# A change to a kernel

A Trainium2 kernel in raw Bass. Each change is traced through the code before it is run; then its result is given, and at the end why.

## The inputs

From the reference program:

~~~python
kernel_name = 'mk_flamingo_gated_d1_seqx_r4_1e13eb'
~~~

The reference program's inputs, by name, type and shape:

~~~text
x: float32 [2, 1024, 256]
ctx_1024: float32 [2, 77, 256]
g_xattn: float32 [1]
g_ffn: float32 [1]
L0_xattn_Wq: float32 [256, 512]
L0_xattn_Wk: float32 [256, 512]
L0_xattn_Wv: float32 [256, 512]
L0_xattn_Wo: float32 [512, 256]
L0_xattn_bo: float32 [256]
L0_ffn_w1: float32 [1024, 256]
L0_ffn_b1: float32 [1024]
L0_ffn_w2: float32 [256, 1024]
L0_ffn_b2: float32 [256]
~~~

## The kernel

This version passes the check below. Parts that the changes do not touch are left out, as marked.

~~~python
from contextlib import ExitStack
import concourse.bass as bass
from concourse import mybir
ALU = mybir.AluOpType
ACT = mybir.ActivationFunctionType
AX = mybir.AxisListType
F32 = mybir.dt.float32
BF16 = mybir.dt.bfloat16
F32R = mybir.dt.float32r
I8 = mybir.dt.int8
P = 128
B, N, D = 2, 1024, 256
M = 77
H, HD = 8, 64
INNER = H * HD
F = 1024
DK = D // P
PAIRS = H // 2
HALF = H // 2 * M
HM = H * M
MP = 2 * M
MW = 80
VW = 2 * MW
HMP = H * MW
MC = HMP // P
FC = F // P
TB = N // P
TILES = B * TB
TP = TILES // 2
# ... lines 30 to 44 stand in the diff
    out_v = out.rearrange("b (p t) d -> p b t d", p=P)
    with ExitStack() as stack:
        def sb(name, shape, dt=F32):
            return stack.enter_context(nc.sbuf_tensor(name, shape, dt))
        def ps(name, shape):
            return stack.enter_context(nc.psum_tensor(name, shape, F32))
        def sem(name):
            return stack.enter_context(nc.semaphore(name))
        x_sb = sb("x_sb", [P, TILES, D])
        ctx_sb = sb("ctx_sb", [M, B, D])
        wq_sb = sb("wq_sb", [P, DK, INNER])
        wk_sb = sb("wk_sb", [P, DK, INNER])
        wv_sb = sb("wv_sb", [P, DK, INNER])
# ... lines 58 to 71 stand in the diff
        kz = sb("kz", [P, B, PAIRS, MP])
        vz = sb("vz", [P, B, PAIRS, VW])
        a_sb = sb("a_sb", [P, 2, B, DK, HM], F32R)
        u_sb = sb("u_sb", [P, 2, B * MC, D], F32R)
        full = sb("full", [P, HM])
        w1q = sb("w1q", [P, FC, D], I8)
        w2q = sb("w2q", [P, DK, F], I8)
        w1T = sb("w1T", [P, DK, F], BF16)
        w2T = sb("w2T", [P, FC, D], BF16)
        b1q = sb("b1q", [P, FC], I8)
        b1z = sb("b1z", [P, FC])
        b2q = sb("b2q", [P, D], I8)
        b2_gated = sb("b2_gated", [P, D])
# ... lines 85 to 90 left out
        xn = sb("xn", [P, 2, D])
        xT = sb("xT", [P, 2, 2, DK, P], F32R)
        mx = sb("mx", [P, 2, H])
        probs = sb("probs", [P, 2, HMP])
        den = sb("den", [P, 2, H])
        rden = sb("rden", [P, 2, H])
        pT = sb("pT", [P, 2, 2, HMP], F32R)
# ... lines 98 to 102 left out
        yq = sb("yq", [P, 2, D], I8)
# ... lines 104 to 107 left out
        tr_ps = ps("tr_ps", [P, 1024])
        h_ps = ps("h_ps", [P, 2, 512])
        of_ps = ps("of_ps", [P, 2, 512])
        pT_ps = tr_ps[:, 0:HMP]
        xT_ps = tr_ps[:, HMP:HMP + D]
        attn_ps = of_ps[:, 0, 0:D]
        yT_ps = of_ps[:, 0, D:D + P // 2]
        ffn_ps = of_ps[:, 1, 0:D]
        wT_ps = of_ps[:, 1, :]
        tr_banks = tr_ps[:, :].rearrange("p (a m) -> p a m", a=2)
        sc_v = sc_ps[:, :, 0:HALF].rearrange("p a (h m) -> p a h m", m=M)
        yT_last = {TILES - 2: sc_ps[:, 0, 0:P // 2], TILES - 1: sc_ps[:, 1, 0:P // 2]}
        ffn_last = {TILES - 5: of_ps[:, 0, 0:D], TILES - 4: tr_ps[:, 0:D], TILES - 3: tr_ps[:, 512:512 + D],
                    TILES - 2: sc_ps[:, 0, 0:D], TILES - 1: sc_ps[:, 1, 0:D]}
        def yT_of(T):
            return yT_last[T] if T in yT_last else yT_ps
# ... lines 124 to 133 stand in the diff
                   (1, 0): h_ps[:, :, 0:HALF], (1, 1): h_ps[:, :, 0:HALF]}
        def a_of(b, c, part):
            return a_sb[:, part, b, c, :].rearrange("p (a m) -> p a m", a=2)
        def u_of(b, n, part):
# ... lines 138 to 156 stand in the diff
        st1_done, mv1_ready, ve1_ready, rstd1_ready = (sem(n) for n in (
            "st1_done", "mv1_ready", "ve1_ready", "rstd1_ready"))
        copied, copied_low = sem("copied"), sem("copied_low")
        xn_ready, xT_psum, xT_high, xT_ready = sem("xn_ready"), sem("xT_psum"), sem("xT_high"), sem("xT_ready")
        scores_ready, max_ready, centered, exp_done = sem("scores_ready"), sem("max_ready"), sem("centered"), sem("exp_done")
        den_ready, rden_ready, probs_ready = sem("den_ready"), sem("rden_ready"), sem("probs_ready")
        pT_psum, pT_high, pT_low = sem("pT_psum"), sem("pT_high"), sem("pT_low")
        attn_psum, x1_ready = sem("attn_psum"), sem("x1_ready")
        st2_done, mv2_ready, ve2_ready, rstd2_ready = (sem(n) for n in (
            "st2_done", "mv2_ready", "ve2_ready", "rstd2_ready"))
        yq_ready, yT_psum, x2T_ready = sem("yq_ready"), sem("yT_psum"), sem("x2T_ready")
        hid_psum, hid_rounded, hid_ready = sem("hid_psum"), sem("hid_rounded"), sem("hid_ready")
        hid_rounded_dve, hid_ready_dve = sem("hid_rounded_dve"), sem("hid_ready_dve")
        bias_added = sem("bias_added")
        ffn_psum, result_ready, stored = sem("ffn_psum"), sem("result_ready"), sem("stored")
        block = stack.enter_context(nc.Block())
        def live(T):
            return 0 <= T < TILES
# ... lines 175 to 197 stand in the diff
                sp.wait_ge(result_ready, 2 * p + 2)
                sp.dma_start(out_v[:, b, t:t + 2, :], x_sb[:, 2 * p:2 * p + 2, :]).then_inc(stored, 16)
            for T in range(TILES - 2, TILES):
                sp.wait_ge(result_ready, T + 1)
                sp.dma_start(out_v[:, T // TB, T % TB, :], x_sb[:, T, :]).then_inc(stored, 16)
            sp.wait_ge(stored, 16 * (TP + 1))
# ... lines 204 to 223 stand in the diff
                nc.gpsimd.tensor_tensor(rstd1[:, t], ve1[:, t], mhalf[:, 0:end - first], ALU.pow).then_inc(rstd1_ready, end - first)
            def normalise_first(T):
                pool.wait_ge(rstd1_ready, T + 1)
                if T >= 2:
                    pool.wait_ge(xT_psum, T - 1)
                nc.gpsimd.tensor_scalar(xn[:, T % 2, :], x_sb[:, T, :], nm1[:, T:T + 1], rstd1[:, T:T + 1],
                                        ALU.add, ALU.mult).then_inc(xn_ready, 1)
            def softmax_scale(T):
                pool.wait_ge(rden_ready, T + 1)
                nc.gpsimd.tensor_tensor(probs_v(T), probs_v(T), rden[:, T % 2, :].unsqueeze(2).to_broadcast([P, H, M]),
                                        ALU.mult).then_inc(probs_ready, 1)
            def normalise_second(T):
# ... lines 236 to 241 left out
                pool.wait_ge(rstd2_ready, T + 1)
                if T >= 2:
                    pool.wait_ge(yT_psum, T - 1)
                nc.gpsimd.tensor_scalar(yq[:, i, :], x_sb[:, T, :], nm2[:, i, 0:1], rstd2[:, i, 0:1],
                                        ALU.add, ALU.mult).then_inc(yq_ready, 1)
            def a_low(c, n):
                pool.wait_ge(copied, n)
                nc.gpsimd.tensor_tensor(a_sb[:, 1, 1, c, :], full[:, :], a_sb[:, 0, 1, c, :].bitcast(F32),
                                        ALU.subtract).then_inc(copied_low, 1)
            def u_low(n):
# ... lines 252 to 257 stand in the diff
                c = 4 * half + 2 * n
                nc.gpsimd.tensor_copy(hid[:, p, c:c + 2, :, :].rearrange("p c i r -> p (c i r)"),
                                      hid_q[:, (2 * k + n) % 4, :]).then_inc(hid_ready, 1)
            def hidden_bias():
                pool.wait_ge(b1_in, 16)
                nc.gpsimd.tensor_scalar(b1q[:, :], b1_sb[:, :], WQ, 1.0, ALU.mult, ALU.mult).then_inc(b1_step, 1)
                pool.wait_ge(b1_step, 1)
                nc.gpsimd.tensor_scalar(b1z[:, :], b1q[:, :], AQ / WQ, 1.0, ALU.mult, ALU.mult).then_inc(b1_ready, 1)
            def output_bias():
                pool.wait_ge(b2_in, 16)
                nc.gpsimd.tensor_scalar(b2q[:, :], b2_sb[:, :], WQ, 1.0, ALU.mult, ALU.mult).then_inc(b2_step, 1)
                pool.wait_ge(b2_step, 1)
                pool.wait_ge(tg_ready, 1)
                nc.gpsimd.tensor_scalar(b2_gated[:, :], b2q[:, :], 1.0 / WQ, tg[:, 1:2], ALU.mult, ALU.mult).then_inc(b2_ready, 1)
            def add_bias(T):
                if T == 0:
                    pool.wait_ge(b2_ready, 1)
                pool.wait_ge(yq_ready, T + 1)
                nc.gpsimd.tensor_tensor(x_sb[:, T, :], x_sb[:, T, :], b2_gated[:, :], ALU.add).then_inc(bias_added, 1)
            rstd_first(0, 2)
            normalise_first(0)
            normalise_first(1)
# ... lines 280 to 291 stand in the diff
                if live(s + 1):
                    softmax_scale(s + 1)
                if s in (0, 1):
# ... lines 295 to 309 stand in the diff
            normalise_second(TILES - 1)
            hidden_widen(K_LAST + 1, 0)
            add_bias(TILES - 1)
            hidden_widen(K_LAST + 2, 0)
            hidden_widen(K_LAST + 3, 0)
        @block.scalar
        def _(act):
            def xT_copy(T):
                act.wait_ge(xT_psum, T + 1)
                nc.scalar.copy(xT[:, T % 2, 0, :, :].rearrange("p c n -> p (c n)"), xT_ps).then_inc(xT_high, 1)
            def exponentials(T):
                act.wait_ge(centered, T + 1)
                nc.scalar.activation(probs_v(T), probs_v(T), ACT.Exp, scale=SCALE).then_inc(exp_done, 1)
# ... lines 323 to 325 left out
            def u_copy(b, n):
                act.wait_ge(u_psum, 3 * b + n + 1)
                nc.scalar.copy(u_of(b, n, 0), u_banks[b, n]).then_inc(u_high, 1)
# ... lines 329 to 331 left out
            def hidden_round(k, n):
# ... lines 333 to 340 left out
                for c in range(2):
                    chunk = 4 * half + 2 * n + c
                    ins = nc.scalar.activation(hid_q[:, (2 * k + n) % 4, D * c:D * c + D], h_ps[:, n, D * c:D * c + D],
                                               ACT.Relu, bias=b1z[:, chunk:chunk + 1])
                ins.then_inc(hid_rounded, 1)
# ... lines 346 to 349 left out
            def round_weights(w_in, w_sb, w_q, done):
                act.wait_ge(w_in, 16)
                src, dst = w_sb[:, :, :].rearrange("p a b -> p (a b)"), w_q[:, :, :].rearrange("p a b -> p (a b)")
                for h in range(2):
                    nc.scalar.activation(dst[:, 1024 * h:1024 * h + 1024], src[:, 1024 * h:1024 * h + 1024], ACT.Copy,
                                         scale=WQ).then_inc(done, 1)
            def w1T_copy():
                act.wait_ge(wT_psum, 1)
                src = wT_ps.bitcast(I8).rearrange("p (n c) -> p c n", c=DK)
                for c in range(DK):
                    nc.scalar.activation(w1T[:, c, :], src[:, c, :], ACT.Copy, scale=1 / WQ).then_inc(w1T_ready, 1)
            def w2T_copy():
                act.wait_ge(wT_psum, 2)
                src = wT_ps.bitcast(I8).rearrange("p (q n e) -> p e q n", q=4, e=2)
                dst = w2T[:, :, :].rearrange("p (q e) n -> p e q n", e=2)
                for e in range(2):
                    nc.scalar.activation(dst[:, e, :, :], src[:, e, :, :], ACT.Copy, scale=1 / (WQ * AQ)).then_inc(w2T_ready, 1)
            act.wait_ge(ctxT_psum, 1)
            nc.scalar.copy(ctxT[:, :, :].rearrange("p c n -> p (c n)"), sc_ps[:, 0, 0:DK * MP]).then_inc(ctxT_ready, 1)
            act.wait_ge(kz_zero, 1)
            act.wait_ge(k_psum, 1)
            for q in range(2):
                nc.scalar.copy(head_blocks(kz, 0, q), pair_bank(0, q)).then_inc(k01_ready, 1)
            for j in range(2):
                act.wait_ge(wqT_psum, j + 1)
                nc.scalar.copy(wqT[:, 2 * j:2 * j + 2, :].rearrange("p c n -> p (c n)"), h_ps[:, j, :]).then_inc(wqT_ready, 1)
            a_copy(0, 0)
            a_copy(0, 1)
            act.wait_ge(xT_psum, 2)
            nc.scalar.copy(xT[:, :, 0, :, :].rearrange("p i c n -> p i (c n)"),
                           h_ps[:, 0, :].rearrange("p (i n) -> p i n", i=2)).then_inc(xT_high, 2)
            act.wait_ge(vz_zero, 1)
# ... lines 382 to 404 stand in the diff
                    round_weights(w1_in, w1_sb, w1q, w1_rounded)
                if s == 1:
                    a_copy(1, 1)
# ... lines 408 to 421 stand in the diff
                if s >= 2:
                    rowsT_second(s - 2)
                if s >= 4:
# ... lines 425 to 431 stand in the diff
            rowsT_second(TILES - 2)
            hidden_round(K_LAST + 1, 0)
            rowsT_second(TILES - 1)
            hidden_round(K_LAST + 2, 0)
# ... lines 436 to 451 stand in the diff
                    dve.wait_ge(st1_done, T + 1)
                    nc.vector.bn_aggr(mv1[:, T, :], st1[:, T, :]).then_inc(mv1_ready, 1)
            def center(T):
                i = T % 2
                dve.wait_ge(scores_ready, T + 1)
                nc.vector.tensor_reduce(mx[:, i, :].rearrange("p (a h) -> p a h", a=2), sc_v, AX.X,
                                        ALU.max).then_inc(max_ready, 1)
                dve.wait_ge(max_ready, T + 1)
                if T >= 2:
                    dve.wait_ge(pT_psum, T - 1)
                nc.vector.tensor_tensor(probs_v(T).rearrange("p (a h) m -> p a h m", a=2), sc_v,
                                        mx[:, i, :].rearrange("p (a h) -> p a h", a=2).unsqueeze(3)
                                        .to_broadcast([P, 2, H // 2, M]), ALU.subtract).then_inc(centered, 1)
# ... lines 465 to 471 left out
            def a_low(b, c):
                dve.wait_ge(a_high, DK * b + c + 1)
                nc.vector.tensor_tensor(a_of(b, c, 1), a_banks[b, c], a_of(b, c, 0).bitcast(F32), ALU.subtract).then_inc(a_ready, 1)
            def u_low(b, n):
                dve.wait_ge(u_high, 3 * b + n + 1)
                nc.vector.tensor_tensor(u_of(b, n, 1), u_banks[b, n], u_of(b, n, 0).bitcast(F32), ALU.subtract).then_inc(u_ready, 1)
            def rowsT_low(T):
                i = T % 2
                dve.wait_ge(xT_high, T + 1)
                nc.vector.tensor_tensor(xT[:, i, 1, :, :].rearrange("p c n -> p (c n)"), xT_ps,
                                        xT[:, i, 0, :, :].rearrange("p c n -> p (c n)").bitcast(F32),
                                        ALU.subtract).then_inc(xT_ready, 1)
            def probsT_low(T):
                dve.wait_ge(pT_high, T + 1)
                if live(T + 3):
                    dve.wait_ge(xT_high, T + 4)
                nc.vector.tensor_tensor(pT[:, T % 2, 1, :], pT_ps, pT[:, T % 2, 0, :].bitcast(F32),
                                        ALU.subtract).then_inc(pT_low, 1)
            def residual(T):
                dve.wait_ge(attn_psum, T + 1)
                nc.vector.scalar_tensor_tensor(out=x_sb[:, T, :], in0=attn_ps, scalar=tg[:, 0:1], in1=x_sb[:, T, :],
                                               op0=ALU.mult, op1=ALU.add).then_inc(x1_ready, 1)
            def stats_second(T):
                dve.wait_ge(x1_ready, T + 1)
                nc.vector.bn_stats(st2[:, T % 2, :], x_sb[:, T, :]).then_inc(st2_done, 1)
                dve.wait_ge(st2_done, T + 1)
                nc.vector.bn_aggr(mv2[:, T % 2, :], st2[:, T % 2, :]).then_inc(mv2_ready, 1)
            def result(T):
                dve.wait_ge(bias_added, T + 1)
                dve.wait_ge(ffn_psum, T + 1)
                nc.vector.scalar_tensor_tensor(out=x_sb[:, T, :], in0=ffn_of(T), scalar=tg[:, 1:2], in1=x_sb[:, T, :],
                                               op0=ALU.mult, op1=ALU.add).then_inc(result_ready, 1)
            def hidden_round(k):
# ... lines 505 to 509 left out
                for c in range(2):
                    chunk = 4 * (k % 2) + 2 + c
                    ins = nc.vector.tensor_scalar(hid_q[:, (2 * k + 1) % 4, D * c:D * c + D], h_ps[:, 1, D * c:D * c + D],
                                                  b1z[:, chunk:chunk + 1], 0.0, ALU.add, ALU.max)
                ins.then_inc(hid_rounded_dve, 1)
            def hidden_widen(k, n):
                if k == K_LAST:
                    dve.wait_ge(hid_rounded, 2 * k + n + 1)
                else:
                    dve.wait_ge(hid_rounded_dve, k - K_LAST)
                c = 4 * (k % 2) + 2 * n
                nc.vector.tensor_copy(hid[:, k // 2, c:c + 2, :, :].rearrange("p c i r -> p (c i r)"),
                                      hid_q[:, (2 * k + n) % 4, :]).then_inc(hid_ready_dve, 1)
            dve.wait_ge(kz_zero, 1)
            dve.wait_ge(k_psum, 2)
# ... lines 525 to 533 stand in the diff
                                    xT[:, :, 0, :, :].rearrange("p i c n -> p i (c n)").bitcast(F32),
                                    ALU.subtract).then_inc(xT_ready, 2)
            dve.wait_ge(v_psum, 2)
            dve.wait_ge(vz_zero, 1)
# ... lines 538 to 571 stand in the diff
            stats_second(TILES - 1)
            hidden_widen(K_LAST, 0)
            result(TILES - 6)
            hidden_widen(K_LAST, 1)
            hidden_round(K_LAST + 1)
            hidden_widen(K_LAST + 1, 1)
            result(TILES - 5)
            hidden_round(K_LAST + 2)
            hidden_widen(K_LAST + 2, 1)
            result(TILES - 4)
            hidden_round(K_LAST + 3)
            hidden_widen(K_LAST + 3, 1)
            for T in range(TILES - 3, TILES):
# ... lines 585 to 593 stand in the diff
                    for c in range(DK):
                        ins = nc.tensor.matmul(tr_ps[:, at:at + MP], w[:, c, P * j:P * j + P], ctxT[:, c, :],
                                               start=(c == 0), stop=(c == DK - 1))
                ins.then_inc(done, 1)
            def score_weights(b, c):
                for j in range(PAIRS):
                    at = MP * (j % 2)
                    ins = nc.tensor.matmul(a_banks[b, c][:, j // 2, at:at + MP], wqT[:, j, P * c:P * c + P], kz[:, b, j, :],
                                           start=True, stop=True)
                    if (b, c, j) == (0, 0, 1):
# ... lines 604 to 619 stand in the diff
                pe.wait_ge(xn_ready, T + 1)
                pe.wait_ge(xT_ready, T)
                if T >= 4:
                    probsT_read(T - 4)
                for c in range(DK):
                    ins = nc.tensor.transpose(xT_ps[:, P * c:P * c + P], xn[:, T % 2, P * c:P * c + P], ident[:, :])
                ins.then_inc(xT_psum, 1)
            def scores(T):
                pe.wait_ge(xT_high, T + 1)
                if T >= 1:
                    pe.wait_ge(centered, T)
                if T == TB:
                    pe.wait_ge(copied_low, DK)
                for p, q in PARTS:
                    if p == 1:
                        pe.wait_ge(xT_ready, T + 1)
                    for c in range(DK):
                        for a in range(2):
                            first, last = (c, p, q) == (0, *PARTS[0]), (c, p, q) == (DK - 1, *PARTS[-1])
                            ins = nc.tensor.matmul(sc_ps[:, a, 0:HALF], xT[:, T % 2, p, c, :],
                                                   a_sb[:, q, T // TB, c, HALF * a:HALF * a + HALF], start=first, stop=last)
                ins.then_inc(scores_ready, 1)
            def probsT(T):
                pe.wait_ge(probs_ready, T + 1)
                if T > 0:
                    probsT_read(T - 1)
                else:
                    pe.wait_ge(pad_set, 6)
                pe.wait_ge(xT_ready, min(T + 3, TILES))
                for c in range(MC):
                    ins = nc.tensor.transpose(pT_ps[:, P * c:P * c + P], probs[:, T % 2, P * c:P * c + P], ident[:, :])
                ins.then_inc(pT_psum, 1)
            def attend(T):
                pe.wait_ge(pT_high, T + 1)
                if T > 0:
                    pe.wait_ge(x1_ready, T)
                if T > 1:
# ... lines 657 to 664 stand in the diff
                        pe.wait_ge(pT_low, T + 1)
                    for c in range(MC):
                        first, last = (c, p, q) == (0, *PARTS[0]), (c, p, q) == (MC - 1, *PARTS[-1])
                        ins = nc.tensor.matmul(attn_ps, pT[:, T % 2, p, P * c:P * c + P], u_sb[:, q, MC * (T // TB) + c, :],
                                               start=first, stop=last)
                ins.then_inc(attn_psum, 1)
            def quantisedT(T):
                pe.wait_ge(yq_ready, T + 1)
                pe.wait_ge(x1_ready, min(T + 2, TILES))
                ins = nc.tensor.transpose(yT_of(T).bitcast(BF16), yq[:, T % 2, :].bitcast(BF16), ident_b[:, :])
                ins.then_inc(yT_psum, 1)
            def hidden(k):
                p, half = k // 2, k % 2
                pe.wait_ge(x2T_ready, 2 * p + 2)
                if k == 0:
                    pe.wait_ge(w1T_ready, 2)
                    pe.wait_ge(u_ready, 4)
                    pe.wait_ge(copied, 3)
                for n in range(2):
# ... lines 684 to 687 left out
                    for c in range(2):
                        chunk = 4 * half + 2 * n + c
                        for d in range(DK):
                            ins = nc.tensor.matmul(h_ps[:, n, D * c:D * c + D], w1T[:, d, P * chunk:P * chunk + P],
                                                   x2T[:, p, d, :, :].rearrange("p i r -> p (i r)"),
                                                   start=(d == 0), stop=(d == DK - 1))
                    ins.then_inc(hid_psum, 1)
            def ffn_half(T, half):
                p, i = T // 2, T % 2
                k = 2 * p + half
                if k < K_LAST:
                    pe.wait_ge(hid_ready, 2 * k + 2)
                else:
                    pe.wait_ge(hid_ready_dve, k - K_LAST + 2)
                if k > K_LAST:
                    pe.wait_ge(hid_ready, K_LAST + k)
                for c in range(4 * half, 4 * half + 4):
                    ins = nc.tensor.matmul(ffn_of(T), hid[:, p, c, i, :], w2T[:, c, :], start=(c == 0), stop=(c == FC - 1))
                if half == 1:
# ... lines 707 to 713 stand in the diff
                ffn_half(T, 1)
            def weights1T():
                pe.wait_ge(w1_rounded, 2)
                pe.wait_ge(u_ready, 3)
                pe.wait_ge(consts, 1)
                for n in range(FC):
                    ins = nc.tensor.transpose(wT_ps.bitcast(BF16)[:, P * n:P * n + P], w1q[:, n, :].bitcast(BF16), ident_b[:, :])
# ... lines 721 to 735 stand in the diff
                for b in range(B):
# ... lines 737 to 746 stand in the diff
                for c in range(DK):
                    ins = nc.tensor.transpose(h_ps[:, j // 2, D * (j % 2) + P * c:D * (j % 2) + P * c + P],
                                              wq_sb[:, c, P * j:P * j + P], ident[:, :])
                if j % 2:
                    ins.then_inc(wqT_psum, 1)
            pe.wait_ge(wqT_ready, 1)
            pe.wait_ge(k01_ready, 2)
            score_weights(0, 0)
            score_weights(0, 1)
            pe.wait_ge(wv_in, 16)
            keysT(wv_sb, v_psum, (0, 1))
            for T in range(2):
                pe.wait_ge(xn_ready, T + 1)
                for c in range(DK):
                    ins = nc.tensor.transpose(h_ps[:, 0, D * T + P * c:D * T + P * c + P], xn[:, T, P * c:P * c + P], ident[:, :])
                ins.then_inc(xT_psum, 1)
# ... lines 763 to 799 stand in the diff
                    ffn_out(s - 6)
                if live(s + 2):
                    scores(s + 2)
                attend(s)
            hidden(K_LAST)
            quantisedT(TILES - 2)
            ffn_out(TILES - 6)
            pe.wait_ge(x1_ready, TILES)
            ffn_half(TILES - 5, 0)
# ... lines 809 to 822 left out
def kernel(**inputs):
# ... lines 824 to 829 left out
    for name in _INS:
        a = _np.ascontiguousarray(inputs[name])
        arrays[f"in_{name}_dram"] = a
        args.append(nc.dram_tensor(f"in_{name}_dram", a.shape, _mybir.dt.from_np(a.dtype), kind="ExternalInput").ap())
    for i, (shape, dtype) in enumerate(_OUTS):
        dt = _mybir.dt.from_np(_np.dtype(dtype))
        args.append(nc.dram_tensor(f"out_{i}_dram", shape, dt, kind="ExternalOutput").ap())
# ... lines 837 to 840 left out
~~~

## The check

Each version is built for the chip and then run in the instruction-level simulator with its race detector on. The run must end, and the outputs must be finite and agree with the reference within bounds. A version can fail by a data race, a semaphore race, a deadlock, NaN or inf, wrong values, a read of memory that it has not written, or a refusal by the build. The simulator fills memory that was never written with NaN and refuses most reads of bytes that still belong to an earlier tile. The race detector takes semaphore waits and drains, with what follows from them, as order. Queue order serves between TensorE's matmuls and transposes, except in the row-tile case below; on another engine it does not order a compute instruction's write after an earlier compute instruction's read, whatever the distance. It also counts as data races, when nothing orders them, two engines on one PSUM bank and 32-partition quadrant, reads included; two matmuls from different row tiles of one tiling mode into one bank and quadrant; and two Pool instructions in which different Q7 cores both read or both write the same 16 partitions, the cores being counted from each operand's start partition. A wait on an engine's compute instruction covers its earlier compute instructions. Most reads of SBUF or PSUM bytes last written under another tensor's name are refused, padding included.

## Change 1, to the kernel above

~~~diff
--- before.py
+++ after.py
@@ -30,15 +30,12 @@
 SCALE = float(HD) ** -0.5
 EPS = 1e-5
 AQ, WQ = 16.0, 64.0
-WARM = (5, 2)
-FIRST_OF = (0, 2, 4, 8, 12)
+WARM = 6
+FIRST_OF = (0, 2, 4, 6, 8, 12)
 K_LAST = TILES - 4
-assert M < MW and HMP % P == 0 and VW % 32 == 0
-U_PIECES = ((0, 0, 128, 0, 0),
-            (1, 0, 32, 0, 128), (1, 32, 32, 1, 0), (1, 64, 64, 1, 32),
-            (2, 0, 64, 1, 96), (2, 64, 64, 2, 0),
-            (3, 0, 64, 2, 64), (3, 64, 32, 2, 128), (3, 96, 32, 3, 0),
-            (4, 0, 128, 3, 32))
+HEAD0 = 1
+WIN = 32
+assert HEAD0 + M <= MW and HMP % P == 0 and VW % WIN == 0 and P % WIN == 0
 PARTS = ((0, 0), (0, 1), (1, 0))
 def flamingo_kernel(nc, x, ctx_in, g_xattn, g_ffn, wq, wk, wv, wo, bo, w1, b1, w2, b2, out):
     x_v = x.rearrange("b (p t) d -> p b t d", p=P)
@@ -58,14 +55,12 @@
         wo_sb = sb("wo_sb", [P, PAIRS, D])
         w1_sb = sb("w1_sb", [P, FC, D])
         w2_sb = sb("w2_sb", [P, DK, F])
-        bo_pad = sb("bo_pad", [P, D])
+        bo_sb = sb("bo_sb", [1, D])
         g_sb = sb("g_sb", [P, 2])
         b1_sb = sb("b1_sb", [P, FC])
         b2_sb = sb("b2_sb", [P, D])
         ident = sb("ident", [P, P])
         ident_b = sb("ident_b", [P, P], BF16)
-        bo_at = sb("bo_at", [P, P])
-        warm = sb("warm", [P, 512], BF16)
         mhalf = sb("mhalf", [P, 4])
         ctxT = sb("ctxT", [P, DK, MP])
         wqT = sb("wqT", [P, PAIRS, D])
@@ -124,10 +119,10 @@
         def ffn_of(T):
             return ffn_last[T] if T in ffn_last else ffn_ps
         def head_blocks(z, j, q):
-            at = q * (z.shape[3] // 2)
+            at = q * (z.shape[3] // 2) + (HEAD0 if z.shape[3] == VW else 0)
             return z[HD * q:HD * q + HD, :, 2 * j:2 * j + 2, at:at + M].rearrange("p b c m -> p c b m")
         def probs_v(T):
-            return probs[:, T % 2, :].rearrange("p (h m) -> p h m", m=MW)[:, :, 0:M]
+            return probs[:, T % 2, :].rearrange("p (h m) -> p h m", m=MW)[:, :, HEAD0:HEAD0 + M]
         def pair_bank(j, q):
             return tr_ps[HD * q:HD * q + HD, 512 * j:512 * j + 2 * MP].rearrange("p (c b m) -> p c b m", c=2, b=B)
         a_banks = {(0, 0): sc_ps[:, :, 0:HALF], (0, 1): of_ps[:, :, 0:HALF],
@@ -138,19 +133,20 @@
             return u_sb[:, part, MC * b + 2 * n:MC * b + min(2 * n + 2, MC), :].rearrange("p c n -> p (c n)")
         u_banks = {(0, 0): h_ps[:, 0, :], (0, 1): h_ps[:, 1, :], (0, 2): ffn_ps,
                    (1, 0): h_ps[:, 0, :], (1, 1): h_ps[:, 1, :], (1, 2): ffn_ps}
-        x_in = [sem(f"x_in{j}") for j in range(4)]
+        x_in = [sem(f"x_in{j}") for j in range(5)]
         ctx_in_sb = sem("ctx_in_sb")
-        wk_in, wq_in, wv_in, wo_in, w1_in, w2_in = (sem(n) for n in ("wk_in", "wq_in", "wv_in", "wo_in", "w1_in", "w2_in"))
+        wk_in = [sem(f"wk_in{j}") for j in range(2)]
+        wq_in, wv_in, wo_in, w1_in, w2_in = (sem(n) for n in ("wq_in", "wv_in", "wo_in", "w1_in", "w2_in"))
         g_in, bo_in, b1_in, b2_in = sem("g_in"), sem("bo_in"), sem("b1_in"), sem("b2_in")
-        warm_set, zeroed, ident_set, consts, kz_zero, vz_zero, pad_set = (sem(n) for n in (
-            "warm_set", "zeroed", "ident_set", "consts", "kz_zero", "vz_zero", "pad_set"))
+        zeroed, ident_set, consts, kz_zero, vz_zero, pad_set = (sem(n) for n in (
+            "zeroed", "ident_set", "consts", "kz_zero", "vz_zero", "pad_set"))
         ctxT_psum, ctxT_ready = sem("ctxT_psum"), sem("ctxT_ready")
         k_psum, k01_ready, k23_ready = sem("k_psum"), sem("k01_ready"), sem("k23_ready")
         wqT_psum, wqT_ready = sem("wqT_psum"), sem("wqT_ready")
         a_psum, a_high, a_ready = sem("a_psum"), sem("a_high"), sem("a_ready")
         v_psum, v01_ready, v23_ready = sem("v_psum"), sem("v01_ready"), sem("v23_ready")
         u_psum, u_high, u_ready = sem("u_psum"), sem("u_high"), sem("u_ready")
-        tg_ready = sem("tg_ready")
+        tg_ready, bo_high, bo_rows = sem("tg_ready"), sem("bo_high"), sem("bo_rows")
         w1_rounded, w2_rounded, wT_psum, w1T_ready, w2T_ready = (sem(n) for n in (
             "w1_rounded", "w2_rounded", "wT_psum", "w1T_ready", "w2T_ready"))
         b1_step, b1_ready, b2_step, b2_ready = sem("b1_step"), sem("b1_ready"), sem("b2_step"), sem("b2_ready")
@@ -175,23 +171,26 @@
         @block.sync
         def _(sp):
             sp.dma_start(ctx_sb[:, :, :], ctx_in.rearrange("b m d -> m b d")).then_inc(ctx_in_sb, 16)
-            sp.dma_start(wk_sb[:, :, :], wk.rearrange("(c p) n -> p c n", p=P)).then_inc(wk_in, 16)
+            for j in range(2):
+                at = INNER // 2 * j
+                sp.dma_start(wk_sb[:, :, at:at + INNER // 2],
+                             wk[:, at:at + INNER // 2].rearrange("(c p) n -> p c n", p=P)).then_inc(wk_in[j], 16)
             sp.dma_start(wq_sb[:, :, :], wq.rearrange("(c p) n -> p c n", p=P)).then_inc(wq_in, 16)
             sp.dma_start(x_sb[:, 0:2, :], x_v[:, 0, 0:2, :]).then_inc(x_in[0], 16)
             sp.dma_start(wv_sb[:, :, :], wv.rearrange("(c p) n -> p c n", p=P)).then_inc(wv_in, 16)
             sp.dma_start(x_sb[:, 2:4, :], x_v[:, 0, 2:4, :]).then_inc(x_in[1], 16)
+            sp.dma_start(x_sb[:, 4:6, :], x_v[:, 0, 4:6, :]).then_inc(x_in[2], 16)
             sp.dma_start(wo_sb[:, :, :], wo.rearrange("(c p) n -> p c n", p=P)).then_inc(wo_in, 16)
+            sp.dma_start(bo_sb[:, :], bo.rearrange("(a n) -> a n", a=1)).then_inc(bo_in, 16)
             sp.dma_start(g_sb[:, 0:1], g_xattn.rearrange("(a n) -> a n", a=1).to_broadcast([P, 1])).then_inc(g_in, 16)
             sp.dma_start(g_sb[:, 1:2], g_ffn.rearrange("(a n) -> a n", a=1).to_broadcast([P, 1])).then_inc(g_in, 16)
+            sp.dma_start(w1_sb[:, :, :].rearrange("p (q e) d -> p q e d", e=2),
+                         w1.rearrange("(q p e) d -> p q e d", p=P, e=2)).then_inc(w1_in, 16)
+            sp.dma_start(x_sb[:, 6:8, :], x_v[:, 0, 6:8, :]).then_inc(x_in[3], 16)
             sp.dma_start(b1_sb[:, :].rearrange("p (q e) -> p q e", e=2),
                          b1.rearrange("(q p e) -> p q e", p=P, e=2)).then_inc(b1_in, 16)
             sp.dma_start(b2_sb[:, :], b2.rearrange("(a n) -> a n", a=1).to_broadcast([P, D])).then_inc(b2_in, 16)
-            sp.wait_ge(consts, 3)
-            sp.dma_start(bo_pad[0:1, :], bo.rearrange("(a n) -> a n", a=1)).then_inc(bo_in, 16)
-            sp.dma_start(x_sb[:, 4:8, :], x_v[:, 0, 4:8, :]).then_inc(x_in[2], 16)
-            sp.dma_start(w1_sb[:, :, :].rearrange("p (q e) d -> p q e d", e=2),
-                         w1.rearrange("(q p e) d -> p q e d", p=P, e=2)).then_inc(w1_in, 16)
-            sp.dma_start(x_sb[:, 8:16, :], x_v[:, 1, :, :]).then_inc(x_in[3], 16)
+            sp.dma_start(x_sb[:, 8:16, :], x_v[:, 1, :, :]).then_inc(x_in[4], 16)
             sp.dma_start(w2_sb[:, :, :], w2.rearrange("(c p) n -> p c n", p=P)).then_inc(w2_in, 16)
             for p in range(TP - 1):
                 b, t = 2 * p // TB, 2 * p % TB
@@ -204,20 +203,17 @@
         @block.gpsimd
         def _(pool):
             nc.gpsimd.memset(ident[:, :], 0.0).then_inc(zeroed, 1)
-            nc.gpsimd.memset(bo_at[:, :], 0.0).then_inc(zeroed, 1)
-            pool.wait_ge(zeroed, 2)
+            pool.wait_ge(zeroed, 1)
             nc.gpsimd.affine_select(out=ident[:, :], in_=ident[:, :], compare_op=ALU.not_equal, fill=1.0, base=0,
                                     pattern=[[-1, P]], channel_multiplier=1).then_inc(ident_set, 1)
             pool.wait_ge(ident_set, 1)
             nc.gpsimd.tensor_copy(ident_b[:, :], ident[:, :]).then_inc(consts, 1)
-            nc.gpsimd.memset(bo_at[0:1, M:M + 1], 1.0).then_inc(consts, 1)
-            nc.gpsimd.memset(bo_pad[:, :], 0.0).then_inc(consts, 1)
             nc.gpsimd.memset(mhalf[:, :], -0.5).then_inc(consts, 1)
             def rstd_first(first, end):
                 t = slice(first, end)
                 pool.wait_ge(mv1_ready, end)
                 if first == 0:
-                    pool.wait_ge(consts, 4)
+                    pool.wait_ge(consts, 2)
                 nc.gpsimd.tensor_scalar(ve1[:, t], mv1[:, t, 1], EPS, 1.0, ALU.add, ALU.mult).then_inc(ve1_ready, 1)
                 nc.gpsimd.tensor_scalar(nm1[:, t], mv1[:, t, 0], -1.0, 1.0, ALU.mult, ALU.mult).then_inc(ve1_ready, 1)
                 pool.wait_ge(ve1_ready, 2 * len([T for T in FIRST_OF if T <= first]))
@@ -252,6 +248,17 @@
                 pool.wait_ge(copied, 3)
                 nc.gpsimd.tensor_tensor(u_of(1, n, 1), full[:, 0:2 * D], u_of(1, n, 0).bitcast(F32),
                                         ALU.subtract).then_inc(copied_low, 1)
+            def bias_rows():
+                pool.wait_ge(bo_in, 16)
+                pool.wait_ge(u_ready, 1)
+                nc.gpsimd.tensor_copy(u_sb[0:1, 0, 0, :], bo_sb[:, :]).then_inc(bo_high, 1)
+                pool.wait_ge(bo_high, 1)
+                nc.gpsimd.tensor_tensor(u_sb[0:1, 1, 0, :], bo_sb[:, :], u_sb[0:1, 0, 0, :].bitcast(F32),
+                                        ALU.subtract).then_inc(bo_rows, 1)
+            def bias_rows_again():
+                pool.wait_ge(bo_rows, 1)
+                pool.wait_ge(u_ready, 4)
+                nc.gpsimd.tensor_copy(u_sb[0:1, :, MC, :], u_sb[0:1, :, 0, :].bitcast(F32)).then_inc(bo_rows, 1)
             def hidden_widen(k, n):
                 p, half = k // 2, k % 2
                 pool.wait_ge(hid_rounded, 2 * k + 1 + n if k <= K_LAST else K_LAST + k + 2)
@@ -280,12 +287,18 @@
             rstd_first(2, 4)
             normalise_first(2)
             normalise_first(3)
-            rstd_first(4, 8)
+            rstd_first(4, 6)
+            normalise_first(4)
             softmax_scale(0)
+            bias_rows()
+            hidden_bias()
+            output_bias()
             for s in range(TILES):
                 if s == 2:
+                    rstd_first(6, 8)
+                if s == 4:
                     rstd_first(8, 12)
-                if live(s + 4):
+                if live(s + 4) and s > 0:
                     normalise_first(s + 4)
                 if live(s - 1):
                     normalise_second(s - 1)
@@ -295,15 +308,12 @@
                     a_low(s, s + 1)
                 if s == 3:
                     u_low(1)
-                if s == 2:
-                    hidden_bias()
-                    output_bias()
+                if s == 5:
+                    bias_rows_again()
                 if s >= 4:
                     hidden_widen(s - 4, 0)
                     hidden_widen(s - 4, 1)
-                if s == 2:
-                    add_bias(0)
-                if live(s - 1) and s >= 2:
+                if live(s - 1):
                     add_bias(s - 1)
                 if s == 6:
                     rstd_first(12, 16)
@@ -382,23 +392,22 @@
             act.wait_ge(v_psum, 1)
             for q in range(2):
                 nc.scalar.copy(head_blocks(vz, 0, q), pair_bank(0, q)).then_inc(v01_ready, 1)
+            xT_copy(2)
+            u_copy(0, 0)
+            exponentials(0)
+            u_copy(0, 1)
+            u_copy(0, 2)
             act.wait_ge(g_in, 32)
             nc.scalar.activation(tg[:, :], g_sb[:, :], ACT.Tanh).then_inc(tg_ready, 1)
-            exponentials(0)
-            u_copy(0, 0)
-            xT_copy(2)
-            u_copy(0, 1)
-            u_copy(0, 2)
             for s in range(TILES):
                 if s == 0:
                     pT_copy(0)
-                    xT_copy(3)
                 if live(s + 1):
                     exponentials(s + 1)
                 if s > 0:
                     pT_copy(s)
-                    if live(s + 3):
-                        xT_copy(s + 3)
+                if live(s + 3):
+                    xT_copy(s + 3)
                 if s == 0:
                     a_copy(1, 0)
                     nc.scalar.copy(full[:, :].rearrange("p (a m) -> p a m", a=2), a_banks[1, 0]).then_inc(copied, 1)
@@ -408,14 +417,13 @@
                     act.wait_ge(copied_low, 1)
                     nc.scalar.copy(full[:, :].rearrange("p (a m) -> p a m", a=2), a_banks[1, 1]).then_inc(copied, 1)
                     w1T_copy()
-                if s == 2:
+                if s == 3:
                     u_copy(1, 0)
-                if s == 3:
                     u_copy(1, 1)
                     act.wait_ge(copied_low, 2)
                     nc.scalar.copy(full[:, 0:2 * D], u_banks[1, 1]).then_inc(copied, 1)
+                    u_copy(1, 2)
                 if s == 4:
-                    u_copy(1, 2)
                     act.wait_ge(b1_ready, 1)
                 if s >= 4:
                     hidden_round(s - 4, 0)
@@ -425,7 +433,7 @@
                     hidden_round(s - 4, 1)
                 if s == 2:
                     round_weights(w2_in, w2_sb, w2q, w2_rounded)
-                if s == 3:
+                if s == 5:
                     w2T_copy()
             hidden_round(K_LAST, 0)
             hidden_round(K_LAST, 1)
@@ -436,16 +444,15 @@
             hidden_round(K_LAST + 3, 0)
         @block.vector
         def _(dve):
-            nc.vector.memset(warm[:, :], 1.0).then_inc(warm_set, 1)
             nc.vector.memset(kz[:, :, :, :], 0.0).then_inc(kz_zero, 1)
             nc.vector.memset(vz[:, :, :, :], 0.0).then_inc(vz_zero, 1)
             for i in range(2):
                 pads = probs[:, i, :].rearrange("p (h m) -> p h m", m=MW)
-                nc.vector.memset(pads[:, 1:H, M:MW], 0.0).then_inc(pad_set, 1)
-                nc.vector.memset(pads[:, 0, M:M + 1], 1.0).then_inc(pad_set, 1)
-                nc.vector.memset(pads[:, 0, M + 1:MW], 0.0).then_inc(pad_set, 1)
+                nc.vector.memset(pads[:, :, HEAD0 + M:MW], 0.0).then_inc(pad_set, 1)
+                nc.vector.memset(pads[:, 1:H, 0:HEAD0], 0.0).then_inc(pad_set, 1)
+                nc.vector.memset(pads[:, 0, 0:HEAD0], 1.0).then_inc(pad_set, 1)
             def stats_first(first, end):
-                dve.wait_ge(x_in[min(first // 2, 2) if first < TB else 3], 16)
+                dve.wait_ge(x_in[min(first, TB) // 2], 16)
                 for T in range(first, end):
                     nc.vector.bn_stats(st1[:, T, :], x_sb[:, T, :]).then_inc(st1_done, 1)
                 for T in range(first, end):
@@ -525,9 +532,10 @@
             for q in range(2):
                 nc.vector.tensor_copy(head_blocks(kz, 1, q), pair_bank(1, q)).then_inc(k23_ready, 1)
             stats_first(0, 2)
+            stats_first(2, 4)
             a_low(0, 0)
-            stats_first(2, 4)
             a_low(0, 1)
+            stats_first(4, 6)
             dve.wait_ge(xT_high, 2)
             nc.vector.tensor_tensor(xT[:, :, 1, :, :].rearrange("p i c n -> p i (c n)"),
                                     h_ps[:, 0, :].rearrange("p (i n) -> p i n", i=2),
@@ -538,34 +546,28 @@
             for q in range(2):
                 nc.vector.tensor_copy(head_blocks(vz, 1, q), pair_bank(1, q)).then_inc(v23_ready, 1)
             center(0)
-            stats_first(4, 8)
+            rowsT_low(2)
+            u_low(0, 0)
             denominators(0)
-            u_low(0, 0)
-            rowsT_low(2)
+            u_low(0, 1)
             center(1)
-            u_low(0, 1)
             u_low(0, 2)
             dve.wait_ge(tg_ready, 1)
             for s in range(TILES):
                 if live(s - 1):
                     residual(s - 1)
                     stats_second(s - 1)
-                if s == 0:
-                    probsT_low(0)
                 if live(s + 1):
                     denominators(s + 1)
-                if s > 0:
-                    probsT_low(s)
+                probsT_low(s)
                 if live(s + 3):
                     rowsT_low(s + 3)
-                if s in (2, 4):
-                    u_low(1, s - 2)
+                if s in (3, 4):
+                    u_low(1, 2 * (s - 3))
                 if live(s - 6):
                     result(s - 6)
-                if s in (0, 1):
-                    stats_first(8 + 2 * s, 10 + 2 * s)
-                if s in (3, 5):
-                    stats_first(9 + s, 11 + s)
+                if 1 <= s <= 5:
+                    stats_first(4 + 2 * s, 6 + 2 * s)
                 if live(s + 2):
                     center(s + 2)
             residual(TILES - 1)
@@ -585,9 +587,9 @@
                 result(T)
         @block.tensor
         def _(pe):
-            def warm_up(times):
-                for _ in range(times):
-                    nc.tensor.matmul(of_ps[:, 1, :], warm[:, 0:P], warm[:, :], start=True, stop=True)
+            def warm_up(cols):
+                nc.tensor.matmul(of_ps[:, 1, 0:cols], nc.const_aps.tensor(1.0, [P, P], BF16),
+                                 nc.const_aps.tensor(1.0, [P, cols], BF16), start=True, stop=True)
             def keysT(w, done, pairs):
                 for j in pairs:
                     at = 512 * (j // 2) + MP * (j % 2)
@@ -604,16 +606,15 @@
                         pe.wait_ge(wqT_ready, 2)
                         pe.wait_ge(k23_ready, 2)
                 ins.then_inc(a_psum, 1)
-            def output_weights(b, n):
-                for c, row, rows, j, col in U_PIECES:
-                    if c // 2 != n:
-                        continue
-                    dst = u_banks[b, n][:, D * (c % 2):D * (c % 2) + D]
-                    ins = nc.tensor.matmul(dst[row:row + rows, :], vz[:, b, j, col:col + rows], wo_sb[:, j, :],
-                                           start=True, stop=(c > 0), tile_position=(0, row))
-                    if c == 0:
-                        ins = nc.tensor.matmul(dst, bo_at[:, :], bo_pad[:, :], start=False, stop=True)
-                ins.then_inc(u_psum, 1)
+            def output_weights(b):
+                for g in range(HMP // WIN):
+                    j, col = g // (VW // WIN), WIN * (g % (VW // WIN))
+                    c, row = g // (P // WIN), WIN * (g % (P // WIN))
+                    dst = u_banks[b, c // 2][:, D * (c % 2):D * (c % 2) + D]
+                    ins = nc.tensor.matmul(dst[row:row + WIN, :], vz[:, b, j, col:col + WIN], wo_sb[:, j, :],
+                                           start=True, stop=True, tile_position=(0, row))
+                    if row + WIN == P and (c % 2 == 1 or c == MC - 1):
+                        ins.then_inc(u_psum, 1)
             def probsT_read(T):
                 pe.wait_ge(pT_low, T + 1)
             def rowsT(T):
@@ -657,8 +658,10 @@
                     pe.wait_ge(x2T_ready, T - 1)
                 if T == 0:
                     pe.wait_ge(u_ready, 3)
+                    pe.wait_ge(bo_rows, 1)
                 if T == TB:
                     pe.wait_ge(u_ready, 5)
+                    pe.wait_ge(bo_rows, 2)
                     pe.wait_ge(copied_low, DK + 1)
                 for p, q in PARTS:
                     if p == 1:
@@ -707,7 +710,7 @@
                     ins.then_inc(ffn_psum, 1)
             def ffn_out(T):
                 if T == 0:
-                    pe.wait_ge(u_ready, 5)
+                    pe.wait_ge(w2T_ready, 2)
                 elif T not in ffn_last:
                     pe.wait_ge(result_ready, T)
                 ffn_half(T, 0)
@@ -721,15 +724,15 @@
                 ins.then_inc(wT_psum, 1)
             def weights2T():
                 pe.wait_ge(w2_rounded, 2)
-                pe.wait_ge(w1T_ready, 2)
+                pe.wait_ge(u_ready, 5)
                 for q in range(4):
                     for o in range(DK):
                         n = DK * q + o
                         ins = nc.tensor.transpose(wT_ps.bitcast(BF16)[:, P * n:P * n + P],
                                                   w2q[:, o, D * q:D * q + D].bitcast(BF16), ident_b[:, :])
                 ins.then_inc(wT_psum, 1)
-            pe.wait_ge(warm_set, 1)
-            warm_up(WARM[0])
+            for _ in range(WARM):
+                warm_up(512)
             pe.wait_ge(ident_set, 1)
             pe.wait_ge(ctx_in_sb, 16)
             for c in range(DK):
@@ -737,10 +740,12 @@
                     ins = nc.tensor.transpose(sc_ps[:, 0, MP * c + M * b:MP * c + M * b + M],
                                               ctx_sb[:, b, P * c:P * c + P], ident[0:M, 0:M])
             ins.then_inc(ctxT_psum, 1)
-            warm_up(WARM[1])
-            pe.wait_ge(wk_in, 16)
+            warm_up(512)
+            warm_up(256)
+            pe.wait_ge(wk_in[0], 16)
             pe.wait_ge(ctxT_ready, 1)
             keysT(wk_sb, k_psum, (0, 1))
+            pe.wait_ge(wk_in[1], 16)
             keysT(wk_sb, k_psum, (2, 3))
             pe.wait_ge(wq_in, 16)
             for j in range(PAIRS):
@@ -763,37 +768,31 @@
             keysT(wv_sb, v_psum, (2, 3))
             pe.wait_ge(a_ready, 2)
             scores(0)
+            pe.wait_ge(v23_ready, 2)
+            rowsT(2)
             pe.wait_ge(wo_in, 16)
             pe.wait_ge(v01_ready, 2)
-            pe.wait_ge(bo_in, 16)
-            output_weights(0, 0)
-            pe.wait_ge(v23_ready, 2)
-            rowsT(2)
-            output_weights(0, 1)
+            output_weights(0)
             scores(1)
-            output_weights(0, 2)
             for s in range(TILES):
                 if live(s + 3):
                     rowsT(s + 3)
-                probsT(s)
                 if s == 0:
                     pe.wait_ge(u_ready, 2)
                     score_weights(1, 0)
+                probsT(s)
                 if s == 1:
                     weights1T()
                     pe.wait_ge(copied, 1)
                     score_weights(1, 1)
-                if s == 2:
+                if s == 3:
                     pe.wait_ge(copied, 2)
-                    output_weights(1, 0)
-                if s == 3:
-                    output_weights(1, 1)
-                    weights2T()
+                    pe.wait_ge(w1T_ready, 2)
+                    output_weights(1)
                 if s >= 4:
                     hidden(s - 4)
-                if s == 4:
-                    pe.wait_ge(w2T_ready, 2)
-                    output_weights(1, 2)
+                if s == 5:
+                    weights2T()
                 if s >= 2:
                     quantisedT(s - 2)
                 if s >= 6:
~~~

### Trace

1. Hunks, in order.
- Constants: `WARM`, `FIRST_OF`, `HEAD0=1`, `WIN=32`; `U_PIECES` goes.
- Buffers: `bo_sb` [1,256] replaces `bo_pad`; `bo_at` and `warm` go.
- `head_blocks` and `probs_v` shift by one column.
- Semaphores: `x_in` has 5, `wk_in` 2, new `bo_high` and `bo_rows`.
- DMAs: `wk` in halves, `x` in finer pieces.
- Pool: `consts` is now 2; `bias_rows`, `bias_rows_again`; biases and `add_bias(0)` earlier.
- ACT: prologue order, s==0 order, batch-1 `u_copy`, `w2T_copy` at s==5.
- DVE: pads, prologue, `u_low` and statistics moved.
- PE: `warm_up` on a constant AP, `output_weights` in 32-column windows, batch-1 work moved.

2. Layout. vz has VW=160 per pair; q=0 fills columns 1..77 and q=1 fills 81..157. Probs head h fills 80h+1..80h+77. Window g uses j=g//5, col=32*(g%5), so its vz column is 32g overall; it lands at chunk g//4, row 32*(g%4), which is also 32g. They match for g=0, 7 and 19. kz has shape[3]=154, so its offset stays 0.

3. Bias row. Probs column 0 of head 0 is 1.0 by `pads[:, 0, 0:HEAD0]`; columns 78..79 and column 0 of the other heads are 0. These are six memsets, and `probsT(0)` waits `pad_set, 6`. The vz column 0 stays zero, so u row 0 starts as zero and then receives bo. `softmax_scale` touches only `probs_v`, so 1.0 survives. The sum gives bo once.

4. Does `bias_rows` race with the u producers? It waits `u_ready, 1`, which is DVE `u_low(0,0)`, itself after `u_high` 1 from ACT. Both writes of chunk 0 precede it. Its low part waits `bo_high, 1`. PE reads only after `pe.wait_ge(bo_rows, 1)`. For batch 1, u_ready 4 is `u_low(1,0)` (three earlier plus one), the chunk index is MC=5, and `attend(8)` waits `bo_rows, 2`. Every Pool operand here starts at partition 0, so the Q7 cores agree. The second `bo_rows` increment waits for the first: no semaphore race.

5. `output_weights` increments: row 96 with c=1, 3, 4 gives three per batch, matching `3 * b + n + 1`. K is 128 throughout, so tiles differ by column only, at `(0, row)`. Each matmul is a complete group, so clearing bits in the shared bank loses no data. ACT reads h bank 0 while PE fills h bank 1, then of bank 1: disjoint banks.

6. Who else holds those banks for batch 0? h bank 0 held rows 0 and 1; `rowsT(2)` waits xT_ready 2, after the DVE read. h bank 1 held wqT, covered by `wqT_ready`. of bank 1 held a(0,1), covered by `a_ready, 2`. vz is covered by v01 and v23.

7. tr bank 1 holds both xT_ps (640..895) and the pT columns 512..639. `rowsT(2)` follows v23_ready 2, so pair_bank(1) is read. `rowsT(3)` waits xT_ready 3. Could `xT_copy(3)` on ACT meet `probsT(0)` on PE? ACT at s==0 still runs `pT_copy(0)` first, which waits for probsT(0); xT_copy(3) comes after exponentials(1). `probsT_low(0)` waits xT_high 4, so DVE follows both ACT reads. At s=7, `rowsT(10)` waits pT_low 7 and xT_ready 10. The bank is never held by two engines.

8. Prologue deadlock? PE: scores(0), rowsT(2), output_weights(0), scores(1). ACT: xT_copy(2), u_copy(0,0), exponentials(0), the rest. DVE: center(0), rowsT_low(2), u_low(0,0), denominators(0), u_low(0,1), center(1). scores(1) needs centered 1, available before DVE's first new wait. exponentials(0) needs the same. Pool normalise_first(4) needs xT_psum 3, which rowsT(2) gives from xn_ready 3 without it. softmax_scale(0) then follows denominators(0). output_bias needs tg_ready, which ACT issues after u_copy(0,2). No cycle.

9. s==0. PE waits u_ready 2, then score_weights(1,0), then probsT(0). DVE gives u_ready 2 before center(1). DVE now does denominators(1) before probsT_low(0); that needs exp_done 2, which needs pT_copy(0) and centered 2, neither dependent on probsT_low. attend(0) waits bo_rows 1, which Pool supplies before its loop.

10. Statistics. DVE stats are at 0, 2, 4, then s=1..5 give 6, 8, 10, 12, 14. `min(first, 8)//2` gives x_in 0,1,2,3 and 4. Pool rstd (6,8) at s=2 needs mv1_ready 8 from DVE s=1; (8,12) at s=4 needs DVE s=3; (12,16) at s=6 needs DVE s=5. FIRST_OF lists the six starts, so the ve1 counts are right. normalise_first(4) precedes the loop and `s > 0` avoids repeating it.

11. Batch 1. At s==3 PE waits copied 2 (both h readers of a(1,1)) and w1T_ready 2 (of bank 1 released). ACT copies (1,0), (1,1), waits copied_low 2 from Pool s=1, gives copied 3, then copies (1,2). DVE `2 * (s - 3)` gives n=0 and 2. hidden(0) at s==4 waits u_ready 4 and copied 3, covering both h banks. weights2T at s==5 waits u_ready 5, so u_low(1,2) has left of bank 1. ffn_out(0) at s==6 waits w2T_ready 2, covering the removed u_ready 5 and the bank. PE needs nothing from w2T_copy within s==5, and ACT reaches it after hidden(1) and quantisedT(3).

12. `add_bias(0)` at s==1 waits b2_ready 1 and yq_ready 1; normalise_second(0) has read x_sb by then, and the DVE statistics precede rstd2. Sound.

13. Weights: keysT(0,1) read wk columns 0..255, exactly the first half; pairs 2 and 3 wait the second. mhalf is covered by `consts, 2`, ident_b by `consts, 1`.

14. `nc.const_aps.tensor(1.0, ...)` in BF16 feeds both matmul operands. Whether that constant exists and is written before PE starts is not printed; the Trainium skill does not say. Its output is overwritten by start=True groups before any read.

15. Forecast: no fault found on the printed lines. The riskiest access is Pool's write of u row 0, closed by `pool.wait_ge(u_ready, 1)` and `pe.wait_ge(bo_rows, 1)`; the constant AP and omitted lines leave some doubt. A pass is expected.

Verdict before the run: it passes the check (chance of passing: 83 in 100).

### Result

The version passed the check. It also gave the right result on a Trainium2 chip.

## Why change 1 passed

A near version failed with a data race:

~~~text
PsumBankConflict: PSUM bank conflict (core 0): PE WRITE(tr_ps) and the earlier Activation READ(tr_ps) both use PSUM bank 3, partitions 0-31, and nothing orders them: the earlier instruction is Activation instruction #17 and engine PE is only synchronized with Activation instructions through #14.
Prior Instruction I-479 : ACT TensorCopy wait:S[xT_psum]>=4 out=[dt.float32r@xT_set+512:[[1024, 128], [1, 256]]] in=[dt.float32@tr_ps_set+640:[[1024, 128], [1, 256]]]  update:S[xT_high]++1
[cut]
~~~

From that version to this one:

~~~diff
--- before.py
+++ after.py
@@ -402,5 +402,4 @@
             for s in range(TILES):
                 if s == 0:
-                    xT_copy(3)
                     pT_copy(0)
                 if live(s + 1):
@@ -408,6 +407,6 @@
                 if s > 0:
                     pT_copy(s)
-                    if live(s + 3):
-                        xT_copy(s + 3)
+                if live(s + 3):
+                    xT_copy(s + 3)
                 if s == 0:
                     a_copy(1, 0)
@@ -559,10 +558,7 @@
                     residual(s - 1)
                     stats_second(s - 1)
-                if s == 0:
-                    probsT_low(0)
                 if live(s + 1):
                     denominators(s + 1)
-                if s > 0:
-                    probsT_low(s)
+                probsT_low(s)
                 if live(s + 3):
                     rowsT_low(s + 3)
~~~

The place most easily broken is `tr_ps` columns 512 to 1023, one PSUM bank. `xT_ps` occupies columns 640 to 895, and `pT_ps` also uses 512 to 639. On PE, `rowsT(3)` comes before `probsT(0)`, and `probsT(0)` waits for `probs_ready` 1, `pad_set` 6 and `xT_ready` 3, none of which says anything of tile 3's ACT copy.

Here ACT issues `pT_copy(0)`, then `exponentials(1)`, then `xT_copy(s + 3)`. `pT_copy`'s body is left out; the order holds if it waits for `pT_psum` 1, so `xT_copy(3)` starts only after PE has written. The next PE write into that bank, `rowsT(4)` at s==1, waits for `xT_ready` 4 and `pT_low` 1, which follow both ACT reads.

The near version ran `xT_copy(3)` before `pT_copy(0)`. Its message names exactly that read: `wait:S[xT_psum]>=4`, at offset 640, 256 columns, instruction #17, with PE synchronized only through #14. The PE write is likely `probsT(0)`; the message does not name it.

The deciding rule, given by the check and by the PSUM page, is that two engines on one bank and quadrant need an order even when their columns differ. The kernel before the change also ran `pT_copy(0)` first.

The trace in hindsight. The forecast was right, and step 7 decided it: it asked whether `xT_copy(3)` could meet `probsT(0)` and closed that with `pT_copy(0)` coming first, the order the near version lacked. Step 7 rests on `pT_copy`'s left-out body and step 9 on that of `denominators`; step 12's claim that the statistics precede `rstd2` rests on left-out lines of `normalise_second`. The run settles these orders for the check. Step 14 left open whether the BF16 constant exists and is written before PE reads it; the simulator pass and the correct result on the chip settle that for this version.

To carry over. When a PSUM copy is moved past another on the same engine, check the bank rather than the columns: find which wait of the next TensorE write into that bank follows the moved read.
